# A change to a kernel

A Trainium2 kernel in raw Bass. Each change is traced through the code before it is run; then its result is given, and at the end why.

## The inputs

From the reference program:

~~~python
kernel_name = 'mk_conv_preact_d4_conv_nchw16_832dc0'
~~~

The reference program's inputs, by name, type and shape:

~~~text
x: float32 [8, 16, 512, 512]
L0_conv_w: float32 [16]
L0_conv_b: float32 [1]
L1_conv_w_real: float32 [16, 16, 3, 3]
L1_conv_w_imag: float32 [16, 16, 3, 3]
L1_conv_b_real: float32 [16]
L1_conv_b_imag: float32 [16]
L2_conv_weight_int8: float32 [16, 16, 3, 3]
L2_conv_scale_weight: float32 [16]
L2_conv_bias: float32 [16]
L3_conv_weight: float32 [16, 16, 3, 3]
~~~

## The kernel

This version passes the check below. Parts that the changes do not touch are left out, as marked.

~~~python
import concourse.bass as bass
from concourse import mybir
from contextlib import ExitStack
import numpy as np
C, H, W = 16, 512, 512
BANDS = 8
J = H // BANDS
P = 128
ITEMS = J + 1
HALF = W // 2
NE = HALF // 2 + 1
NO = HALF // 2
XH = NO + NE + 1
HB = BANDS // 2
# ... lines 15 to 17 left out
X_SCALE = 32.0
# ... lines 19 to 32 left out
def tables():
# ... lines 34 to 39 left out
    t["gmean2"] = ((c2[:, None] // 2 == c2[None, :] // 2) / 16.0).astype(np.float32)
    t["perm"] = ((s1[:, None] == 0) & (c1[:, None] == c2[None, :])).astype(np.float32)
    t["bandmask"] = (s1[:, None] == np.arange(BANDS)[None, :]).astype(np.float32)
# ... lines 43 to 92 left out
    for j in range(J):
        f = kappa * np.cos(2 * np.pi * (J * np.arange(BANDS) + j) / H)
        g = kappa * np.sin(2 * np.pi * (J * np.arange(BANDS) + j) / H)
        (fh, fl), (gh, gl) = halves(f), halves(g)
        one = np.full(BANDS, kappa, np.float16)
# ... lines 98 to 102 left out
    t["hi_rows"] = np.stack([e < 2, e == 2], 1).astype(np.float32)
    t["tapmask"] = np.stack([(s2[:, None] == np.arange(BANDS)[None, :] + a - 1) for a in range(3)], 1).astype(np.float32)
    return t
def wait_alone(eng, sem, value, passed):
    eng.wait_ge(sem, value)
    eng.sem_inc(passed, 1)
def program(nc, x, w0, b0, w1r, w1i, b1r, b1i, w2, sw2, b2, w3, out):
# ... lines 110 to 112 left out
    AX = mybir.AxisListType.X
    B = x.shape[0]
    consts = {k: nc.inline_tensor(v, name="c_" + k).ap() for k, v in tables().items()}
    gscr = nc.dram_tensor("row_weights", (ITEMS, P, GW), f16, kind="Internal").ap()
    x2s = nc.dram_tensor("after_layer1", (B, H, C, W), f32, kind="Internal").ap()
    ctx = ExitStack()
    with ctx:
# ... lines 120 to 123 left out
        def sem(name, c=ctx):
            return c.enter_context(nc.semaphore(name))
        X = sb("X", [P, J, 2, HALF])
        Xf = X[:, :, :, :].rearrange("p j a w -> p j (a w)")
        saved = sb("saved", [P, B, 3])
        ident = sb("ident", [P, P])
        chain = sem("dve_chain")
        links = [0]
        passed = sem("passed")
# ... lines 133 to 139 left out
        with ExitStack() as p1:
# ... lines 141 to 173 left out
            pE, pS = pP[:, 0], pP[:, 1]
            pair = pP[:, :].rearrange("p a w -> p (a w)")
            PAIRS = J // 2
            tables_in = sem("tables_in", p1)
            setup_in = sem("setup_in", p1)
            small_in, small_out = sem("small_in", p1), sem("small_out", p1)
            rstd_done, var_ready = sem("rstd_done", p1), sem("var_ready", p1)
            sum_x_done, sq_x_done = sem("sum_x_done", p1), sem("sq_x_done", p1)
            mix_ready = sem("mix_ready", p1)
            pair_done, pair_free = sem("pair_done", p1), sem("pair_free", p1)
            loaded = [sem(f"loaded{k}", p1) for k in range(4)]
            def image_view(b):
                return x[b].rearrange("c (s j) w -> s c j w", s=BANDS)
# ... lines 187 to 199 left out
            def mixing_scales(link):
# ... lines 201 to 203 left out
                nc.vector.sem_inc(small_in, 1)
            def mixing_bias(link, small_n):
                nc.vector.wait_ge(small_out, small_n + 1)
                link(nc.vector.tensor_tensor(bias_y[:, :], bias0[:, :], pS[:, 2:3], ALU.subtract))
                nc.vector.sem_inc(mix_ready, 1)
# ... lines 209 to 211 left out
            def quarter(dst, left, j, r, c, start, stop):
                return nc.tensor.matmul(dst[c * HP:(c + 1) * HP], left, Xf[r * HP:(r + 1) * HP, j], start=start, stop=stop)
# ... lines 214 to 220 left out
            with ExitStack() as p0:
                trig = sb("trig", [P, J, 3], f32, p0)
                bandmask = sb("bandmask", [P, BANDS], f32, p0)
# ... lines 224 to 245 left out
                image_in = [sem(f"image_in{c}", p0) for c in range(J // 4)]
                staged_0 = [sem(f"staged_0_{s}", p0) for s in range(4)]
                rows_made = sem("rows_made", p0)
                masks_ready = sem("masks_ready", p0)
                comp_ready = sem("comp_ready", p0)
                hi_ready = sem("hi_ready", p0)
                lo_ready = sem("lo_ready", p0)
                edge_ready = sem("edge_ready", p0)
                stored = [sem(f"rows_stored{k}", p0) for k in range(2)]
                edge_stored = sem("edge_stored", p0)
                first = [(t, consts[n]) for n, t in (
                    ("trig", trig), ("half_band", half_band), ("edgemask", edgemask))]
                loads = [(t, consts[n]) for n, t in (
# ... lines 259 to 266 left out
                def spread_lo(k, t):
                    return nc.gpsimd.tensor_tensor(
                        gbuf[:, k, t, 3 * GB:GW].rearrange("p (x s o) -> p x s o", s=HB, o=C),
                        comph[:, k, 1, t].rearrange("p (x o) -> p x o", o=C).unsqueeze(2).broadcast_to([P, 9, HB, C]),
                        maskh[:, :].unsqueeze(1).unsqueeze(3).broadcast_to([P, 9, HB, C]), ALU.mult)
                def whole(t):
                    return t[tuple(slice(None) for _ in t.shape)]
                with nc.Block() as block:
                    @block.sync
                    def _(sp):
                        def repeated(dst, src, done):
                            flat = whole(dst) if len(dst.shape) == 2 else whole(dst).rearrange("p a b o -> p (a b o)")
                            sp.dma_start(flat, src.unsqueeze(0).broadcast_to([BANDS, C, flat.shape[1]])).then_inc(done, 16)
                        for src, dst in ((w1r, vr), (w1i, vi)):
                            repeated(dst, src, tables_in)
                        for dst, src in first:
                            sp.dma_start(whole(dst), src).then_inc(tables_in, 16)
                        repeated(mix0c, w0, setup_in)
                        for dst, src in ((bre, b1r), (bim, b1i)):
                            sp.dma_start(whole(dst), src.rearrange("(c a) -> c a", a=1).unsqueeze(0).broadcast_to([BANDS, C, 1])).then_inc(setup_in, 16)
                        sp.dma_start(whole(bias0), b0.rearrange("(a n) -> a n", a=1).broadcast_to([P, 1])).then_inc(setup_in, 16)
                        for dst, src in loads:
                            sp.dma_start(whole(dst), src).then_inc(setup_in, 16)
# ... lines 290 to 303 left out
                    def _(act):
                        for c in range(J // 4):
                            act.dma_start(Xf[:, 4 * c:4 * c + 4], image_view(0)[:, :, 4 * c:4 * c + 4]).then_inc(image_in[c], 16)
                        def stream(p):
                            act.dma_start(stage_0[:, p % 4].rearrange("p (t w) -> p t w", t=2),
                                          image_view(1 % B)[:, :, 2 * p:2 * p + 2]).then_inc(staged_0[p % 4], 16)
# ... lines 310 to 319 left out
                        act.sem_inc(sum_x_done, 1)
                        act.sem_inc(sq_x_done, 1)
# ... lines 322 to 333 left out
                        for k in range(4):
                            act.sem_inc(loaded[k], 16 * (J // 4))
                    @block.vector
                    def _(dve):
                        for k in range(2):
                            dve.sem_inc(stored[k], 16)
# ... lines 340 to 347 left out
                        def put(dst, k, src, sign):
                            link(nc.vector.tensor_scalar(dst[:, :, k], src, float(sign), None, ALU.mult))
                        for k, src, sign in ((0, vi[:, 1], -1), (1, vr[:, 1], 1), (2, vi[:, 1], 1)):
                            put(base, k, src, sign)
                        for k, src, sign in ((0, sp_[:, 1], -1), (1, sp_[:, 0], 1), (2, sp_[:, 1], 1)):
                            put(wc, k, src, sign)
                        for k, src, sign in ((0, df_[:, 0], 1), (1, df_[:, 1], 1), (2, df_[:, 0], -1)):
                            put(ws, k, src, sign)
                        dve.sem_inc(masks_ready, 1)
# ... lines 357 to 385 left out
                        link(nc.vector.tensor_tensor(mix0[:, :].rearrange("p (s o) -> p s o", o=C),
                                                     mix0c[:, :].unsqueeze(1).broadcast_to([P, BANDS, C]),
                                                     bandmask[:, :].unsqueeze(2).broadcast_to([P, BANDS, C]), ALU.mult))
# ... lines 389 to 394 left out
                        variance(link, pS, 0)
# ... lines 396 to 398 left out
                        with dve.Fori(0, J // 4) as g:
                            for k in range(2):
                                y = pM[:, 2 * k:2 * k + 2].rearrange("p a w -> p (a w)")
                                dve.wait_ge(pair_done, g * 2 + k + 1)
                                nc.vector.tensor_reduce(ymax[:, bass.ds(g * 2 + k, 1)], y, AX, ALU.max)
                                nc.vector.tensor_reduce(ymin[:, bass.ds(g * 2 + k, 1)], y, AX, ALU.min).then_inc(pair_free, 1)
                        dve.wait_ge(stored[0], 16 * (J // 4 + 1))
                        for e, (a, re, im, sr, si) in enumerate(((0, vr, vi, 1, 1), (0, vi, vr, -1, 1),
                                                                 (2, vr, vi, 1, 1), (2, vi, vr, 1, -1))):
                            for k, src, sign in ((0, im[:, a], -si), (1, re[:, a], sr), (2, im[:, a], si)):
                                link(nc.vector.tensor_scalar(edge[:, e, :, k], src, float(sign), None, ALU.mult))
                        for e in range(4):
                            dst = edgef if e == 0 else edget
                            link(nc.vector.tensor_tensor(dst[:, :].rearrange("p (x s o) -> p x s o", s=HB, o=C),
                                                         edge[:, e].rearrange("p a b o -> p (a b) o").unsqueeze(2).broadcast_to([P, 9, HB, C]),
                                                         edgemask[:, e].unsqueeze(1).unsqueeze(3).broadcast_to([P, 9, HB, C]), ALU.mult))
# ... lines 415 to 418 left out
                        dve.sem_inc(edge_ready, 1)
                        links[0] = link.n
                    @block.tensor
                    def _(pe):
                        pe.sem_inc(pair_free, 1)
                        small(0, pS[:, 0:2], gmean1[:, :], mv[:, :])
                        small(1, pS[:, 2:3], mix0[:, :], rm[:, :])
# ... lines 426 to 441 left out
            with ExitStack() as pm:
# ... lines 443 to 486 left out
                def s_(n):
                    return sem(n, pm)
                stored = [s_(f"tile_stored{k}") for k in range(4)]
                gw_in = [s_(f"row_weights_in{k}") for k in range(4)]
                staged = [s_(f"staged{k}") for k in range(2)]
                y_done, lin_done, leaky_done, added_pool, added_dve = (
                    s_("y_done"), s_("lin_done"), s_("leaky_done"), s_("added_pool"), s_("added_dve"))
                rows_ready, edge_done, bn_done = s_("rows_ready"), s_("edge_done"), s_("bn_done")
                scale0_ready, sq_done = s_("scale0_ready"), s_("sq_done")
                sum_done = s_("sum_done")
                norm1_ready = s_("norm1_ready")
                xn_ready, fold_ready = s_("xn_ready"), s_("fold_ready")
                t_done, xt_hi, xt_lo = s_("t_done"), s_("xt_hi"), s_("xt_lo")
                f_done, xh_hi, xh_lo = s_("f_done"), s_("xh_hi"), s_("xh_lo")
                yt_done, yt_hi, yt_lo = s_("yt_done"), s_("yt_hi"), s_("yt_lo")
                zo_ready, x2_ready, sq2_done = s_("zo_ready"), s_("x2_ready"), s_("sq2_done")
                z_done, z_free, edge_hi, edge_ready = s_("z_done"), s_("z_free"), s_("edge_hi"), s_("edge_ready")
                even_done = s_("even_done")
                tile_stats = s_("tile_stats")
                pads_ready = s_("pads_ready")
# ... lines 507 to 518 left out
                def _(sp):
                    for k in range(4):
                        sp.sem_inc(stored[k], 16)
                    def row_weights(b, u, k):
# ... lines 523 to 527 left out
                        sp.dma_start(back[:, k], consts["back"][u]).then_inc(gw_in[k], 16)
                    def store(b, j, k, n):
                        wait_alone(sp, stored[k], (b * (J // 4) + n + 1) * 16, passed)
                        sp.wait_ge(x2_ready, b * J + j + 1)
                        sp.dma_start(x2s[b].rearrange("(s j) c w -> j s c w", s=BANDS)[j], Xf[:, j]).then_inc(stored[k], 16)
                    def load(b, j, k, n, more):
                        wait_alone(sp, loaded[k], (b * (J // 4) + n) * 16, passed)
                        wait_alone(sp, tile_stats, (b - 1) * J + j + 1, passed)
                        wait_alone(sp, sq2_done, (b - 1) * J + j + 1 + 4, passed)
                        wait_alone(sp, stored[k], ((b - 1) * (J // 4) + n + 2) * 16, passed)
                        if more:
                            sp.dma_start(Xf[:, j], image_view(b)[:, :, j]).then_inc(loaded[k], 16)
                        else:
                            sp.dma_start(Xf[:, j], x2s[0].rearrange("(j s) c w -> (s c) j w", s=BANDS)[:, j]).then_inc(loaded[k], 16)
# ... lines 542 to 545 left out
                    def turn(b, n, k, g, more, last):
# ... lines 547 to 550 left out
                        if 4 <= n < J + 4 if isinstance(n, int) else True:
                            load(b + 1, n - 4, k, g - 1, more)
# ... lines 553 to 567 left out
                    if B > 2:
                        with sp.Fori(0, B - 2) as b:
                            image(b, True, False)
                    if B > 1:
                        image(B - 2, True, True)
                    image(B - 1, False, True)
                    for k in range(4):
                        sp.wait_ge(stored[k], 16 * (B * J // 4 + 1))
                    for k in range(4):
                        sp.wait_ge(loaded[k], (B + 1) * (J // 4) * 16)
                @block.gpsimd
                def _(pool):
                    nc.gpsimd.memset(xh[:, :, :, :, :], 0.0).then_inc(pads_ready, 1)
                    pool.wait_ge(pads_ready, 1)
# ... lines 582 to 600 left out
                    with pool.Fori(0, B) as b:
# ... lines 602 to 619 left out
                def _(act):
                    def leaky(b, g, k):
                        dst = pM[:, k] if k == 2 else rl[:, k]
# ... lines 623 to 625 left out
                        nc.scalar.activation(dst, pM[:, k], ACT.Relu, bias=relu_b[:, :],
# ... lines 627 to 665 left out
                    def step(b, i, k4, on, more=False, g=None):
# ... lines 667 to 674 left out
                        if on(1):
                            act.wait_ge(f_done, b * ITEMS + i)
                            scale = (EDGE_XH_SCALE / F_SCALE if isinstance(i, int) and i == 1
                                     else XH_SCALE / (X_SCALE * F_SCALE))
# ... lines 679 to 694 left out
                    act.wait_ge(pads_ready, 1)
                    act.sem_inc(sq_done, 2)
                    act.sem_inc(added_pool, 3)
                    act.sem_inc(sq2_done, 4)
# ... lines 699 to 722 left out
                    if B > 2:
                        with act.Fori(0, B - 2) as b:
                            image(b, True)
                    for b in range(max(B - 2, 0), B):
                        act.sem_inc(sum_x_done, PAIRS)
                        act.sem_inc(sq_x_done, PAIRS)
                        image(b, False)
                @block.tensor
                def _(pe):
                    pe.sem_inc(z_done, Z_CREDIT)
                    def next_pair(b, p):
# ... lines 734 to 736 left out
                        mix_pair(p, pE, pS)
# ... lines 738 to 757 left out
                    def three(dst, left, right, first=False, last=False):
                        for n, (p, q) in enumerate(((0, 0), (0, 1), (1, 0))):
                            m = nc.tensor.matmul(dst, left(p), right(q), start=first and n == 0, stop=last and n == 2)
# ... lines 761 to 825 left out
                    pe.wait_ge(pads_ready, 1)
                    with pe.Fori(0, B) as b:
                        n = b * SMALL + 2
                        small(n, pS[0:2, 0:P], ext[:, :], ident[:, :])
                        small(n + 1, pS[:, 0:2], ext_rows[:, :], ident[0:2, 0:2])
# ... lines 831 to 838 left out
                        small(n + 2, pS[:, 0:1], gmean_dc[:, :], rows[:, 1:2])
                        small(n + 3, pS[:, 1:2], gmean1[:, :], mv[:, 1:2])
                        for i in range(ITEMS + 3):
                            step(b, i, i % 4, lambda n, i=i: 0 <= i - n < ITEMS)
                            if i == 5:
                                small(n + 4, pS[:, 0:2], gmean1[:, :], mv[:, :])
                            if i == 10:
                                small(n + 5, pS[:, 2:3], mix0[:, :], rm[:, :])
# ... lines 847 to 856 left out
                def _(dve):
                    def pair_max(b, p):
                        dve.wait_ge(pair_done, (b + 1) * PAIRS + p + 1)
                        nc.vector.tensor_reduce(ymax[:, bass.ds(p, 1)], pair, AX, ALU.max)
                    def pair_min(b, p):
                        nc.vector.tensor_reduce(ymin[:, bass.ds(p, 1)], pair, AX, ALU.min).then_inc(pair_free, 1)
                    def extremes(link, top, bottom):
                        link(nc.vector.tensor_reduce(ext[:, 0:1], top[:, :], AX, ALU.max))
                        link(nc.vector.tensor_reduce(lk[:, 0:1], bottom[:, :], AX, ALU.min))
# ... lines 866 to 877 left out
                    def even_part(link, b, u, k):
# ... lines 879 to 890 left out
                        else:
                            j = u - 1
                            dve.wait_ge(zo_ready, b * J + u)
                            nc.vector.scalar_tensor_tensor(out=X[:, j], in0=pZ[:, 0:HALF].unsqueeze(1).broadcast_to([P, 2, HALF]),
                                                           scalar=1.0 / (Y_SCALE * I_SCALE), in1=X[:, j], op0=ALU.mult, op1=ALU.add,
                                                           accum_out=sum2[:, bass.ds(j, 1)]).then_inc(z_free, 1)
                    def step(link, b, i, k, on, p=None):
# ... lines 898 to 907 left out
                        if whole_tile:
                            j = i - 6
                            dve.wait_ge(x2_ready, b * J + j + 1)
                            nc.vector.tensor_reduce(tmax[:, bass.ds(j, 1)], Xf[:, j], AX, ALU.max)
                        if on(1):
                            dve.wait_ge(xh_hi, q + i)
                            scale = (EDGE_XH_SCALE / F_SCALE if isinstance(i, int) and i == 1
                                     else XH_SCALE / (X_SCALE * F_SCALE))
# ... lines 916 to 920 left out
                        if whole_tile:
                            nc.vector.tensor_reduce(tmin[:, bass.ds(j, 1)], Xf[:, j], AX, ALU.min).then_inc(tile_stats, 1)
# ... lines 923 to 930 left out
                    dve.wait_ge(pads_ready, 1)
                    N_IMAGE = 59
                    for b in range(B):
# ... lines 934 to 939 left out
                        link(nc.vector.tensor_reduce(ext_row[:, :], pS[0:2, 0:P].rearrange("p (s c) -> p c s", s=BANDS), AX, ALU.max))
                        nc.vector.tensor_copy(ext_rows[:, :].rearrange("p (s c) -> p s c", s=BANDS),
                                              ext_row[:, :].unsqueeze(1).broadcast_to([2, BANDS, C])).then_inc(small_in, 1)
                        dve.wait_ge(small_out, n + 2)
                        nc.vector.tensor_tensor(lk[:, 0:1], pS[:, 0:1], bias_y[:, :], ALU.add)
                        link(nc.vector.scalar_tensor_tensor(out=lk[:, 1:2], in0=pS[:, 1:2], scalar=-1.0, in1=bias_y[:, :],
# ... lines 946 to 950 left out
                        link(nc.vector.reciprocal(sc0[:, :], den[:, :]))
# ... lines 952 to 961 left out
                        dve.sem_inc(scale0_ready, 1)
# ... lines 963 to 978 left out
                        link(nc.vector.tensor_reduce(var[:, 0:1], sq1[:, :, :].rearrange("p k g -> p (k g)"), AX, ALU.add))
# ... lines 980 to 985 left out
                        variance(link, pS, n + 3, mean_x[:, 0:1])
# ... lines 987 to 992 left out
                        link(nc.vector.tensor_scalar(rs1[:, :], rstd[:, :], X_SCALE, None, ALU.mult))
                        link(nc.vector.tensor_scalar(bs1[:, :], rm[:, :], -X_SCALE, None, ALU.mult))
                        link(nc.vector.scalar_tensor_tensor(out=bse[:, :], in0=rm[:, :], scalar=-float(H), in1=plain_slot[:, :],
                                                            op0=ALU.mult, op1=ALU.mult))
                        dve.sem_inc(norm1_ready, 1)
                        for i in range(LAG + 1):
                            step(link, b, i, i % 2, lambda n, i=i: 0 <= i - n < ITEMS)
                            if i == 2:
                                wait_alone(dve, sum_x_done, (b + 1) * PAIRS + 1, passed)
                                link(nc.vector.tensor_reduce(mv[:, 0:1], sum_x[:, :], AX, ALU.add))
                                wait_alone(dve, sq_x_done, (b + 1) * PAIRS + 1, passed)
                                link(nc.vector.tensor_reduce(mv[:, 1:2], sq_x[:, :], AX, ALU.add))
                                nc.vector.tensor_scalar(mv[:, :], mv[:, :], 1.0 / (J * W), None, ALU.mult).then_inc(small_in, 1)
                            if i == 6:
                                variance(link, pS, n + 4)
# ... lines 1008 to 1015 left out
                        dve.sem_inc(passed, 1)
# ... lines 1017 to 1023 left out
                        link(nc.vector.tensor_reduce(mv[:, 0:1], sum2[:, :], AX, ALU.add))
# ... lines 1025 to 1027 left out
                        link(nc.vector.tensor_reduce(var[:, 0:1], sq2[:, :], AX, ALU.add))
                        nc.vector.tensor_scalar(mv[:, 1:2], var[:, 0:1], 1.0 / (J * W), None, ALU.mult).then_inc(small_in, 1)
                        variance(link, pT, n + 6)
                        scaled_mean(link, b * 3 + 3)
                        link(nc.vector.tensor_tensor(gm[:, 0:1], gm[:, 0:1], mean_1[:, 0:1], ALU.add))
                        extremes(link, tmax, tmin)
                        nc.vector.tensor_tensor(lk[:, 1:2], ext[:, 0:1], gm[:, 0:1], ALU.subtract)
                        link(nc.vector.tensor_tensor(lk[:, 0:1], gm[:, 0:1], lk[:, 0:1], ALU.subtract))
                        link(nc.vector.tensor_tensor(lk[:, 0:1], lk[:, 0:1], lk[:, 1:2], ALU.max))
                        nc.vector.tensor_copy(saved[:, b, 0:1], gm[:, 0:1])
                        nc.vector.tensor_copy(saved[:, b, 1:2], rstd[:, :])
                        link(nc.vector.tensor_tensor(saved[:, b, 2:3], lk[:, 0:1], rstd[:, :], ALU.mult))
                        for p in range(PAIRS - 3, PAIRS):
                            pair_max(b, p)
                            pair_min(b, p)
                        assert link.n == N_IMAGE, link.n
                    links[0] += B * N_IMAGE
# ... lines 1045 to 1051 stand in the diff
            ones = sb("ones", [1, P], f32, p2)
            half_pow = sb("half_pow2", [P, 1], f32, p2)
            taps2 = sb("taps2", [P, 3, P], f16, p2)
            halo2 = sb("halo2", [96, P], f16, p2)
            taps3 = sb("taps3", [P, 3, 2, P], f16, p2)
            halo3 = sb("halo3", [HALO3, 3, P], f16, p2)
            bias2 = sb("bias2", [P, 1], f32, p2)
            wscale2 = sb("wscale2", [P, 1], f32, p2)
            oscale2 = sb("oscale2", [P, 1], f32, p2)
            per_chan = sb("per_chan", [P, B, 3], f32, p2)
            qscale = sb("qscale", [P, B], f32, p2)
            qbias = sb("qbias", [P, B], f32, p2)
            amax = sb("amax", [P, 2], f32, p2)
            arow = sb("arow", [1, 2], f32, p2)
            qstep = sb("qstep", [P, 2], f32, p2)
            pS = ps("pS2", [P, W], p2)
            with ExitStack() as p0:
                w2c = sb("w2c", [P, 3, 3, C], f32, p0)
                w3c = sb("w3c", [P, 3, 3, C], f32, p0)
                tapmask = sb("tapmask", [P, 3, BANDS], f32, p0)
                acc = sb("acc", [P, 3, P], f32, p0)
                tmp = sb("tmp", [P, 3, P], f32, p0)
                hs2 = sb("hs2", [96, P], f32, p0)
                hs3 = sb("hs3", [HALO3, 3, P], f32, p0)
# ... lines 1076 to 1081 stand in the diff
                with nc.Block() as block:
                    @block.sync
                    def _(sp):
                        n = 0
# ... lines 1086 to 1101 stand in the diff
                        for d in range(3):
# ... lines 1103 to 1111 stand in the diff
                        nc.vector.memset(hs2[:, :], 0.0)
                        nc.vector.memset(hs3[:, :, :], 0.0)
# ... lines 1114 to 1134 stand in the diff
                        link(nc.vector.tensor_tensor(hs3[:, :], hs3[:, :], hs3h[:, :], ALU.subtract))
# ... lines 1136 to 1163 stand in the diff
                scaled = sb("scaled", [P, 4, W], f32, pm)
                unused = sb("unused2", [P, 2, W], mybir.dt.bfloat16, pm)
                sum3 = sb("sum3", [P, J], f32, pm)
                sq3 = sb("sq3", [P, J], f32, pm)
                q = sb("q", [P, RING, W + 2], f16, pm)
                qhalo = sb("qhalo", [6 * C, RING, W + 2], f16, pm)
                zero = sb("zero", [3 * C, W], f16, pm)
                one_col = sb("one_col", [P, 1], f32, pm)
                xn = sb("xn3", [P, 2, W + 2], f32, pm)
                xs = sb("xs3", [P, 3, RING, W + 2], f16, pm)
                xhalo = sb("xhalo", [HALO3, RING, W + 2], f16, pm)
                wrap = sb("wrap", [3 * C, W + 2], f16, pm)
                result = sb("result", [P, 4, W], f32, pm)
                mv = sb("mv2", [P, 2], f32, pm)
                gm = sb("gm2", [P, 2], f32, pm)
                var = sb("var2", [P, 2], f32, pm)
                rstd = sb("rstd2", [P, 1], f32, pm)
                rs3 = sb("rs3", [P, 1], f32, pm)
                bs3 = sb("bs3", [P, 1], f32, pm)
                pC2 = ps("pC2", [P, 4, W], pm)
                pC3 = ps("pC3", [P, 2, W], pm)
# ... lines 1185 to 1190 stand in the diff
                stats_in, stats_out, var_ready, rstd_done, norm3_ready = (
                    s_("stats2_in"), s_("stats2_out"), s_("var2_ready"), s_("rstd2_done"), s_("norm3_ready"))
                xn_ready, pads3_ready, hi_ready, lo_ready, conv3_done, x4_ready = (
                    s_("xn3_ready"), s_("pads3_ready"), s_("hi3_ready"), s_("lo3_ready"), s_("conv3_done"), s_("x4_ready"))
                xhalo_in = [s_(f"xhalo_in{k}") for k in range(4)]
                wrap_in = s_("wrap_in")
                out_stored = [s_(f"out_stored{k}") for k in range(4)]
                loaded2 = [s_(f"loaded2_{k}") for k in range(2)]
                CONV2_CREDIT = RING - 1
                OUT_SCALE3 = 1.0 / (X_SCALE * W_SCALE)
                TURNS = DELAY + J + 7
                def live(n, lo, hi):
                    return not isinstance(n, int) or lo <= n < hi
# ... lines 1204 to 1213 left out
                def _(sp):
                    for k in range(4):
                        sp.sem_inc(out_stored[k], 16)
# ... lines 1217 to 1235 left out
                    def halos3(b, t, k):
                        src = (k - 1) % RING
                        sp.wait_ge(lo_ready, b * ITEMS + t)
                        sp.wait_ge(hi_ready, b * ITEMS + t)
                        if isinstance(t, int) and t == 1:
                            sp.dma_start(xhalo[0:3 * C, 1], xs[P - C:P, :, 1]).then_inc(xhalo_in[0], 16)
                            return
                        past = (k - 3) % RING
                        sp.dma_start(two(xhalo[3 * C:6 * C], past, 2 * W + 4), rows(0, src)).then_inc(xhalo_in[past // 2], 16)
                        if isinstance(t, int) and t == 3:
                            sp.dma_start(wrap[:, :], xs[0:C, :, 2]).then_inc(wrap_in, 16)
                        if isinstance(t, int) and t == J + 1:
                            sp.dma_start(xhalo[0:3 * C, 0], xs[P - C:P, :, 0]).then_inc(xhalo_in[0], 16)
                            sp.wait_ge(wrap_in, (b + 1) * 16)
                            sp.dma_start(xhalo[3 * C:6 * C, 0], wrap[:, :]).then_inc(xhalo_in[0], 16)
                        else:
                            sp.dma_start(two(xhalo[0:3 * C], src, 2 * W + 4), rows(P - C, src)).then_inc(xhalo_in[src // 2], 16)
                    def store(b, v, k):
                        tile, slot = v - 1, (k - 9) % 4
                        sp.wait_ge(x4_ready, b * J + v)
                        sp.dma_start(out[b].rearrange("c (j s) w -> j s c w", s=BANDS)[tile], result[:, slot]).then_inc(out_stored[slot], 16)
                    for k in range(2):
                        sp.sem_inc(loaded2[k], 16 * (J // 4))
                    def both(b, c3, c2):
                        def step(t, k, g):
                            if c2 and k % 2 == 0 and live(t, DELAY, DELAY + J + 1):
                                halos2(b + 1, t - DELAY, k)
                            if c3 and k % 2 == 1 and live(t, 1, J + 2):
                                halos3(b, t, k)
                            if c3 and live(t, 9, J + 9):
                                store(b, t - 8, k)
                        return step
                    turns(sp, both(-1, False, True), DELAY)
                    if B > 1:
                        with sp.Fori(0, B - 1) as b:
                            turns(sp, both(b, True, True), 0)
                    turns(sp, both(B - 1, True, False), 0)
                    for k in range(4):
# ... lines 1274 to 1283 stand in the diff
                        nc.gpsimd.tensor_tensor(xn[:, k, W + 1:W + 2], xn[:, k, 1:2], one_col[:, :],
                                                ALU.mult).then_inc(pads3_ready, 1)
                    with pool.Fori(0, B) as b:
                        pool.wait_ge(var_ready, b + 1)
                        nc.gpsimd.tensor_tensor(rstd[:, :], var[:, 1:2], half_pow[:, :], ALU.pow).then_inc(rstd_done, 1)
                        circular(b, 0, 0)
                        with pool.Fori(0, J // RING) as g:
                            for k in range(RING):
                                circular(b, g * RING + k + 1, (k + 1) % 2)
                @block.scalar
                def _(act):
                    def scale2(b, w, k, g):
                        if k % 2 == 0:
                            wait_alone(act, loaded2[k % 4 // 2], (b * (J // 4) + 2 * g - 3 + k // 4 + 1) * 16, passed)
                        if not (isinstance(w, int) and w < 4):
                            wait_alone(act, q_ready, b * J + w - 3, passed)
                        nc.scalar.activation(scaled[:, k % 4], Xf[:, w], ACT.Identity, bias=qbias[:, bass.ds(b, 1)],
                                             scale=qscale[:, bass.ds(b, 1)]).then_inc(scaled_ready, 1)
                    def square3(b, j, k):
                        act.wait_ge(sq3_done, b * J + j + 1)
                        act.wait_ge(x3_ready, b * J + j + 1)
                        nc.scalar.activation(unused[:, k % 2], Xf[:, j], ACT.Square, bias=bias2[:, :],
# ... lines 1306 to 1312 left out
                    def high(b, i, k):
# ... lines 1314 to 1316 left out
                        nc.scalar.activation(xs[:, 0:3:2, k], xn[:, (k - 1) % 2].unsqueeze(1).broadcast_to([P, 2, W + 2]), ACT.Copy).then_inc(hi_ready, 1)
                    def load(b, w, k, g):
                        slot = (k - 10) % 4 // 2
                        wait_alone(act, x4_ready, (b - 1) * J + w + 2, passed)
                        wait_alone(act, loaded2[slot], (b * (J // 4) + 2 * g - 3 + (k + 2) // 4) * 16, passed)
                        act.dma_start(Xf[:, bass.ds(w, 2)],
                                     x2s[b].rearrange("(j s) c w -> (s c) j w", s=BANDS)[:, bass.ds(w, 2)]).then_inc(loaded2[slot], 16)
                    def both(b, c3, c2):
                        def step(t, k, g):
# ... lines 1326 to 1332 left out
                            if c3 and c2 and k % 2 == 0 and live(t, 10, J + 10):
                                load(b + 1, t - 10, k, g)
# ... lines 1335 to 1337 left out
                    act.wait_ge(pads_ready, PADS2)
                    act.sem_inc(sq3_done, 2)
                    turns(act, both(-1, False, True), DELAY)
                    if B > 1:
                        with act.Fori(0, B - 1) as b:
                            act.wait_ge(norm3_ready, b + 1)
                            turns(act, both(b, True, True), 0)
                    act.wait_ge(norm3_ready, B)
                    turns(act, both(B - 1, True, False), 0)
                @block.tensor
                def _(pe):
                    pe.sem_inc(conv2_done, CONV2_CREDIT)
                    def conv2(b, w, k, g):
# ... lines 1351 to 1353 left out
                        done = w // RING if isinstance(w, int) else g - 3 + (k + 7) // 8
                        pe.wait_ge(qhalo_in[m], b * (32 * (J // RING) + (16 if m in (0, 3) else 0)) + 32 * (done + 1) + fixed)
# ... lines 1356 to 1361 left out
                    def conv3(b, v, k, g):
                        slot, own, bank = (k + 2) % RING, (k + 3) % RING, pC3[:, k % 2]
                        m = slot // 2
                        done = v // RING if isinstance(v, int) else g + (k - 6) // 8
                        pe.wait_ge(xhalo_in[m], 32 * (b * (9 if m == 0 else 8) + done + 1))
# ... lines 1367 to 1372 left out
                        for d in range(3):
                            mm = nc.tensor.matmul(bank, halo3[:, d], xhalo[:, slot, d:d + W], start=False, stop=d == 2)
                        mm.then_inc(conv3_done, 1)
                    def stats(b):
                        pe.wait_ge(stats_in, b + 1)
                        nc.tensor.matmul(pS[:, 0:2], gmean2[:, :], mv[:, :], start=True, stop=True).then_inc(stats_out, 1)
                    def both(b, c3, c2):
                        def step(t, k, g):
                            w, v = t - DELAY - 5, t - 6
                            if c2 and live(w, 0, J):
                                conv2(b + 1, w, k, g)
                            if c3 and live(v, 1, J + 1):
                                conv3(b, v, k, g)
# ... lines 1386 to 1391 stand in the diff
                            turns(pe, both(b, True, True), 0)
                            stats(b + 1)
                    turns(pe, both(B - 1, True, False), 0)
                @block.vector
                def _(dve):
                    N_IMAGE = 7
                    def clip(b, w, k):
                        dve.wait_ge(scaled_ready, b * J + w + 1)
                        nc.vector.tensor_scalar(scaled[:, k % 4], scaled[:, k % 4], 127.0, -127.0, ALU.min, ALU.max).then_inc(clipped, 1)
                    def quant(b, w, k):
                        dve.wait_ge(clipped, b * J + w + 1)
                        dve.wait_ge(conv2_done, b * J + w + 1)
                        nc.vector.tensor_scalar(q[:, (k + 5) % RING, 1:W + 1], scaled[:, k % 4], MAGIC, -MAGIC, ALU.add,
                                                ALU.add).then_inc(q_ready, 1)
                    def update(b, w, k):
                        dve.wait_ge(conv2_done, b * J + w + 1 + CONV2_CREDIT)
                        nc.vector.scalar_tensor_tensor(out=Xf[:, w], in0=pC2[:, (k - 2) % 4], scalar=oscale2[:, :], in1=Xf[:, w],
# ... lines 1409 to 1434 left out
                    def stats(b):
                        link = Chain(links[0] + b * N_IMAGE)
                        wait_alone(dve, x3_ready, (b + 1) * J, passed)
                        link(nc.vector.tensor_reduce(mv[:, 0:1], sum3[:, :], AX, ALU.add))
                        wait_alone(dve, sq3_done, (b + 1) * J + 2, passed)
                        link(nc.vector.tensor_reduce(mv[:, 1:2], sq3[:, :], AX, ALU.add))
                        link(nc.vector.scalar_tensor_tensor(out=mv[:, 0:1], in0=mv[:, 0:1], scalar=1.0 / (J * W), in1=bias2[:, :],
                                                            op0=ALU.mult, op1=ALU.add))
                        nc.vector.tensor_scalar(mv[:, 1:2], mv[:, 1:2], 1.0 / (J * W), None, ALU.mult).then_inc(stats_in, 1)
                        dve.wait_ge(stats_out, b + 1)
                        link(nc.vector.tensor_copy(gm[:, :], pS[:, 0:2]))
                        link(nc.vector.scalar_tensor_tensor(out=var[:, 0:1], in0=gm[:, 0:1], scalar=gm[:, 0:1], in1=gm[:, 1:2],
                                                            op0=ALU.mult, op1=ALU.subtract))
                        nc.vector.tensor_scalar(var[:, 1:2], var[:, 0:1], -1.0, 1e-5, ALU.mult, ALU.add).then_inc(var_ready, 1)
                        nc.vector.tensor_tensor(gm[:, 0:1], gm[:, 0:1], bias2[:, :], ALU.subtract)
                        dve.wait_ge(rstd_done, b + 1)
                        link(nc.vector.tensor_scalar(rs3[:, :], rstd[:, :], X_SCALE, None, ALU.mult))
                        link(nc.vector.scalar_tensor_tensor(out=bs3[:, :], in0=rs3[:, :], scalar=-1.0, in1=gm[:, 0:1],
# ... lines 1453 to 1459 stand in the diff
                    if B > 1:
                        with dve.Fori(0, B - 1) as b:
                            turns(dve, both(b, True, True), 0)
                            stats(b + 1)
                    turns(dve, both(B - 1, True, False), 0)
_INS = ["x", "w0", "b0", "w1r", "w1i", "b1r", "b1i", "w2", "sw2", "b2", "w3"]
def layouts(i):
    def spectrum(w):
        return np.ascontiguousarray(np.transpose(w, (0, 2, 3, 1))[:, ::-1, ::-1]).reshape(C, 144)
    w = np.asarray(i["L0_conv_w"])
    return {
        "x": np.asarray(i["x"]),
        "w0": np.ascontiguousarray(np.stack([np.roll(w, o) for o in range(C)]).T),
# ... lines 1473 to 1478 left out
        "sw2": np.asarray(i["L2_conv_scale_weight"]),
        "b2": np.asarray(i["L2_conv_bias"]),
# ... lines 1481 to 1497 left out
~~~

## The check

Each version is built for the chip and then run in the instruction-level simulator with its race detector on. The run must end, and the outputs must be finite and agree with the reference within bounds. A version can fail by a data race, a semaphore race, a deadlock, NaN or inf, wrong values, a read of memory that it has not written, or a refusal by the build. The simulator fills memory that was never written with NaN and refuses most reads of bytes that still belong to an earlier tile.

## Change 1, to the kernel above

~~~diff
--- before.py
+++ after.py
@@ -1045,7 +1045,7 @@
         RING = 8
         DELAY = 12
         HALO3 = 6 * C + 2
-        PADS2 = 4
+        PADS2 = 3
         with ExitStack() as p2:
             gmean2 = sb("gmean2", [P, P], f32, p2)
             perm = sb("perm", [P, P], f32, p2)
@@ -1076,6 +1076,7 @@
                 hs3h = sb("hs3h", [HALO3, 3, P], f16, p0)
                 hi_rows = sb("hi_rows", [HALO3, 2], f32, p0)
                 in_ = sem("setup2_in", p0)
+                taps_in = sem("setup2_taps_in", p0)
                 zeroed = sem("zeroed", p0)
                 to_pe = sem("setup2_to_pe", p0)
                 from_pe = sem("setup2_from_pe", p0)
@@ -1086,16 +1087,16 @@
                         def load(dst, src):
                             nonlocal n
                             n += 16
-                            sp.dma_start(dst, src).then_inc(in_, 16)
-                        load(gmean2[:, :], consts["gmean2"])
+                            sp.dma_start(dst, src).then_inc(done, 16)
+                        done = taps_in
                         load(perm[:, :], consts["perm"])
+                        load(wscale2[:, :], sw2.rearrange("(c a) -> c a", a=1).unsqueeze(0).broadcast_to([BANDS, C, 1]))
                         load(tapmask[:, :, :], consts["tapmask"])
                         for dst, src in ((w2c, w2), (w3c, w3)):
                             load(dst[:, :].rearrange("p b a o -> p (b a o)"),
                                  src.rearrange("c b a o -> c (b a o)").unsqueeze(0).broadcast_to([BANDS, C, 144]))
-                        for dst, src in ((bias2, b2), (wscale2, sw2)):
-                            load(dst[:, :], src.rearrange("(c a) -> c a", a=1).unsqueeze(0).broadcast_to([BANDS, C, 1]))
-                        load(hi_rows[:, :], consts["hi_rows"])
+                        done = in_
+                        n = 0
                         sp.wait_ge(zeroed, 1)
                         load(hs2[0:3 * C, 0:C], w2[:, :, 0])
                         load(hs2[3 * C:6 * C, P - C:P], w2[:, :, 2])
@@ -1103,9 +1104,12 @@
                             load(hs3[0:3 * C, d, 0:C], w3[:, d, 0].unsqueeze(1).broadcast_to([C, 3, C]))
                             load(hs3[3 * C:6 * C, d, P - C:P], w3[:, d, 2].unsqueeze(1).broadcast_to([C, 3, C]))
                         load(hs3[6 * C:HALO3, 1], b2.rearrange("(a n) -> a n", a=1).unsqueeze(1).broadcast_to([2, BANDS, C]))
+                        load(bias2[:, :], b2.rearrange("(c a) -> c a", a=1).unsqueeze(0).broadcast_to([BANDS, C, 1]))
+                        load(gmean2[:, :], consts["gmean2"])
+                        load(hi_rows[:, :], consts["hi_rows"])
                         sp.wait_ge(in_, n)
-                        sp.sem_inc(in_, 1)
-                    n_in = 16 * (3 + 4 + 1 + 9) + 1
+                    n_taps = 16 * 5
+                    n_in = 16 * (9 + 3)
                     @block.vector
                     def _(dve):
                         link = Chain(links[0])
@@ -1114,21 +1118,40 @@
                         nc.vector.memset(ones[:, :], 1.0)
                         link(nc.vector.memset(half_pow[:, :], -0.5))
                         dve.sem_inc(zeroed, 1)
-                        dve.wait_ge(in_, n_in)
+                        link(nc.vector.tensor_reduce(amax[:, 0:1], saved[:, :, 2], AX, ALU.max))
+                        dve.sem_inc(to_pe, 1)
+                        dve.wait_ge(from_pe, 1)
+                        link(nc.vector.tensor_reduce(arow[:, 0:1], pS[0:1, 0:P], AX, ALU.max))
+                        link(nc.vector.tensor_scalar(arow[:, 1:2], arow[:, 0:1], 2.0 ** -7, None, ALU.mult))
+                        dve.sem_inc(to_pe, 1)
+                        dve.wait_ge(from_pe, 2)
+                        link(nc.vector.tensor_copy(qstep[:, 0:1], pS[:, 256:257]))
+                        link(nc.vector.reciprocal(qstep[:, 1:2], qstep[:, 0:1]))
+                        dve.sem_inc(to_pe, 1)
+                        dve.wait_ge(taps_in, n_taps)
+                        def over_taps(w, a):
+                            return w[:, :, a].unsqueeze(2).broadcast_to([P, 3, BANDS, C])
+                        def over_columns(a):
+                            return tapmask[:, a].unsqueeze(1).unsqueeze(3).broadcast_to([P, 3, BANDS, C])
                         for w, hi, lo in ((w2c, taps2[:, :, :], None), (w3c, taps3[:, :, 0, :], taps3[:, :, 1, :])):
-                            for d in range(3):
-                                for a in range(3):
-                                    dst = acc if a == 0 else tmp
-                                    link(nc.vector.tensor_tensor(dst[:, d].rearrange("p (s o) -> p s o", o=C),
-                                                                 w[:, d, a].unsqueeze(1).broadcast_to([P, BANDS, C]),
-                                                                 tapmask[:, a].unsqueeze(2).broadcast_to([P, BANDS, C]), ALU.mult))
-                                    if a:
-                                        link(nc.vector.tensor_tensor(acc[:, d], acc[:, d], tmp[:, d], ALU.add))
+                            for a in range(3):
+                                dst = acc if a == 0 else tmp
+                                link(nc.vector.tensor_tensor(dst[:, :].rearrange("p d (s o) -> p d s o", o=C),
+                                                             over_taps(w, a), over_columns(a), ALU.mult))
+                                if a:
+                                    link(nc.vector.tensor_tensor(acc[:, :], acc[:, :], tmp[:, :], ALU.add))
                             if lo is not None:
                                 link(nc.vector.tensor_scalar(acc[:, :], acc[:, :], W_SCALE, None, ALU.mult))
                             link(nc.vector.tensor_copy(hi, acc[:, :]))
                             if lo is not None:
                                 link(nc.vector.tensor_tensor(lo, acc[:, :], hi, ALU.subtract))
+                        dve.wait_ge(from_pe, 3)
+                        link(nc.vector.tensor_tensor(oscale2[:, :], wscale2[:, :], qstep[:, 0:1], ALU.mult))
+                        link(nc.vector.tensor_copy(per_chan[:, :, :].rearrange("p b n -> p (b n)"), pS[:, 384:384 + 3 * B]))
+                        link(nc.vector.tensor_scalar(qscale[:, :], per_chan[:, :, 1], qstep[:, 1:2], None, ALU.mult))
+                        link(nc.vector.scalar_tensor_tensor(out=qbias[:, :], in0=per_chan[:, :, 0], scalar=-1.0, in1=qscale[:, :],
+                                                            op0=ALU.mult, op1=ALU.mult))
+                        dve.wait_ge(in_, n_in)
                         link(nc.vector.tensor_copy(halo2[:, :], hs2[:, :]))
                         link(nc.vector.tensor_scalar(hs3[:, :], hs3[:, :], W_SCALE, None, ALU.mult))
                         link(nc.vector.tensor_copy(hs3h[:, :], hs3[:, :]))
@@ -1136,28 +1159,15 @@
                         link(nc.vector.tensor_scalar(hs3[:, :], hs3[:, :], hi_rows[:, 1:2], None, ALU.mult))
                         link(nc.vector.scalar_tensor_tensor(out=halo3[:, :], in0=hs3h[:, :], scalar=hi_rows[:, 0:1],
                                                             in1=hs3[:, :], op0=ALU.mult, op1=ALU.add))
-                        link(nc.vector.tensor_reduce(amax[:, 0:1], saved[:, :, 2], AX, ALU.max))
-                        dve.sem_inc(to_pe, 1)
-                        dve.wait_ge(from_pe, 1)
-                        link(nc.vector.tensor_reduce(arow[:, 0:1], pS[0:1, 0:P], AX, ALU.max))
-                        link(nc.vector.tensor_scalar(arow[:, 1:2], arow[:, 0:1], 2.0 ** -7, None, ALU.mult))
-                        dve.sem_inc(to_pe, 1)
-                        dve.wait_ge(from_pe, 3)
-                        link(nc.vector.tensor_copy(qstep[:, 0:1], pS[:, 256:257]))
-                        link(nc.vector.reciprocal(qstep[:, 1:2], qstep[:, 0:1]))
-                        link(nc.vector.tensor_tensor(oscale2[:, :], wscale2[:, :], qstep[:, 0:1], ALU.mult))
-                        link(nc.vector.tensor_copy(per_chan[:, :, :].rearrange("p b n -> p (b n)"), pS[:, 384:384 + 3 * B]))
-                        link(nc.vector.tensor_scalar(qscale[:, :], per_chan[:, :, 1], qstep[:, 1:2], None, ALU.mult))
-                        link(nc.vector.scalar_tensor_tensor(out=qbias[:, :], in0=per_chan[:, :, 0], scalar=-1.0, in1=qscale[:, :],
-                                                            op0=ALU.mult, op1=ALU.mult))
                         links[0] += link.n
                     @block.tensor
                     def _(pe):
-                        pe.wait_ge(in_, n_in)
                         pe.wait_ge(to_pe, 1)
                         nc.tensor.matmul(pS[0:1, 0:P], amax[:, 0:1], ident[:, :], start=True, stop=True).then_inc(from_pe, 1)
                         pe.wait_ge(to_pe, 2)
                         nc.tensor.matmul(pS[:, 256:257], ones[:, :], arow[:, 1:2], start=True, stop=True).then_inc(from_pe, 1)
+                        pe.wait_ge(to_pe, 3)
+                        pe.wait_ge(taps_in, n_taps)
                         nc.tensor.matmul(pS[:, 384:384 + 3 * B], perm[:, :], saved[:, :, :].rearrange("p b n -> p (b n)"),
                                          start=True, stop=True).then_inc(from_pe, 1)
             with ExitStack() as pm:
@@ -1185,6 +1195,7 @@
                 def s_(n):
                     return sem(n, pm)
                 pads_ready = s_("pads2_ready")
+                ones_ready = s_("ones2_ready")
                 scaled_ready, clipped, q_ready, conv2_done, x3_ready, sq3_done = (
                     s_("scaled_ready"), s_("clipped"), s_("q_ready"), s_("conv2_done"), s_("x3_ready"), s_("sq3_done"))
                 qhalo_in = [s_(f"qhalo_in{k}") for k in range(4)]
@@ -1274,10 +1285,12 @@
                         sp.wait_ge(out_stored[k], (B * (J // 4) + 1) * 16)
                 @block.gpsimd
                 def _(pool):
-                    nc.gpsimd.memset(q[:, :, :], 0.0).then_inc(pads_ready, 1)
+                    nc.gpsimd.memset(q[:, :, 0:W + 2:W + 1], 0.0).then_inc(pads_ready, 1)
                     nc.gpsimd.memset(zero[:, :], 0.0).then_inc(pads_ready, 1)
                     nc.gpsimd.memset(one_col[:, :], 1.0).then_inc(pads_ready, 1)
                     pool.wait_ge(pads_ready, PADS2)
+                    nc.gpsimd.memset(xhalo[6 * C:HALO3], X_SCALE).then_inc(ones_ready, 1)
+                    pool.wait_ge(ones_ready, 1)
                     def circular(b, i, k):
                         pool.wait_ge(xn_ready, b * ITEMS + i + 1)
                         nc.gpsimd.tensor_tensor(xn[:, k, 0:1], xn[:, k, W:W + 1], one_col[:, :], ALU.mult)
@@ -1386,6 +1399,7 @@
                         return step
                     pe.wait_ge(pads_ready, PADS2)
                     turns(pe, both(-1, False, True), DELAY)
+                    pe.wait_ge(ones_ready, 1)
                     stats(0)
                     if B > 1:
                         with pe.Fori(0, B - 1) as b:
@@ -1453,7 +1467,6 @@
                                                             op0=ALU.mult, op1=ALU.mult))
                         dve.sem_inc(norm3_ready, 1)
                         assert link.n == N_IMAGE, link.n
-                    nc.vector.memset(xhalo[6 * C:HALO3], X_SCALE).then_inc(pads_ready, 1)
                     dve.wait_ge(pads_ready, PADS2)
                     turns(dve, both(-1, False, True), DELAY)
                     stats(0)
~~~

### Trace

1. The diff, hunk by hunk.
   - `PADS2` goes from 4 to 3.
   - A semaphore `taps_in` is added in `p0`.
   - SP's loads are split: `perm`, `wscale2`, `tapmask`, `w2c`, `w3c` count on `taps_in`. The `hs2`/`hs3` loads plus `bias2`, `gmean2`, `hi_rows` count on `in_`. The trailing `sp.sem_inc(in_, 1)` goes, and `n_taps`, `n_in` are redefined.
   - DVE takes the `amax`/`arow`/`qstep` part first, then taps (one instruction over all three d), then `oscale2`/`per_chan`/`qscale`/`qbias`, then `halo2`/`halo3`.
   - PE drops `in_`, and gains `to_pe` 3 and `taps_in` before its third matmul, all in bank `pS2`.
   - A semaphore `ones_ready` is added in `pm`.
   - Pool's memset of `q` covers only two columns, and Pool takes over the memset of `xhalo[6 * C:HALO3]`. PE waits `ones_ready` before `stats(0)`, and the DVE memset goes.

2. Do the load counts agree with the waits? On `taps_in`: perm, wscale2, tapmask, w2c, w3c are five loads, 80, and `n_taps = 16 * 5` is 80. On `in_`: two `hs2` loads, `for d in range(3)` with two each gives six, one `b2` row, then bias2, gmean2, hi_rows. That is 12, so 192, equal to `n_in = 16 * (9 + 3)`. SP's own `n` is reset by `n = 0` after the taps loads, so `sp.wait_ge(in_, n)` also asks 192. `done` is assigned in the enclosing function before the first `load` call. The DMA page of the Trainium skill warns that an intermediate value on a shared semaphore says nothing about which bytes landed; both waits are for the full totals, so no other set of increments can meet them.

3. Can SP or DVE wait in a circle? SP issues five loads, then waits `zeroed` 1. DVE raises it with `dve.sem_inc(zeroed, 1)` right after its memsets and before any wait on SP. DVE then goes `to_pe` 1, waits `from_pe` 1; PE waits only `to_pe` 1 and runs. DVE raises 2, waits `from_pe` 2; PE's second matmul gives 2. DVE raises 3 before waiting on taps; PE needs 3 and 80, runs matmul three, `from_pe` 3. DVE's later `dve.wait_ge(from_pe, 3)` passes. No cycle.

4. Does any PSUM access collide in `pS2`? All three outputs share one 2 KiB bank: columns 0..127, 256, and 384 onward. The PSUM page says two engines must be kept apart by bank and quadrant, not by address. DVE's read of `pS[0:1, 0:P]` is linked before `to_pe` 2. Its read of `pS[:, 256:257]` is linked, then the reciprocal is linked, then `to_pe` 3; only after that does PE write column 384. The `per_chan` copy follows `from_pe` 3, after which PE writes no more in this block. The earlier form had matmuls two and three back to back with one wait for 3; the new third credit is exactly what keeps the new early read apart. `start=True` clears bits, not data, and nothing accumulates across the three.

5. Are PE's operands written, now that it no longer waits `in_`? `amax[:, 0:1]` is linked before `to_pe` 1. `ident` belongs to the outer context. `ones` is memset before the linked `half_pow` memset and before `to_pe` 2. `perm` is covered by `taps_in` 80, `saved` by the previous block. The body of `Chain` is left out, but its use before `sem_inc` here is the form printed elsewhere in the kernel.

6. Are the merged tap operands the same product? `w[:, :, a]` of `[P, 3, 3, C]` is `[P, 3, C]`; `unsqueeze(2)` and broadcast give `[P, 3, 8, 16]` indexed (d, s, o) = w[d, a, o], the same indices as `w[:, d, a]`. `tapmask[:, a]` is `[P, 8]`, becoming `[P, 1, 8, 1]` and then `[P, 3, 8, 16]`. The destination splits 128 into 8 times 16. Three free dimensions on DVE `tensor_tensor` with zero steps appear in the printed edge code with `[P, 9, HB, C]`, so the operand form is accepted. For a = 0 `acc` is written whole; a = 1 and 2 go through `tmp` and add, each linked. For `w3c`, `acc` is overwritten only after the linked copy to `taps2`. The sum order is unchanged.

7. Do moved consumers have their data? `oscale2` needs `wscale2`, on `taps_in`, and `qstep`. `halo2`, `hs3`, `hi_rows` come after `dve.wait_ge(in_, n_in)`. `bias2` and `gmean2` are used only in the next block, and SP and DVE both wait 192 first. `hs2`/`hs3` loads still follow `zeroed`. `links[0] += link.n` follows the new number of links by itself.

8. Does the `PADS2` wait still hold? Pool alone now increments `pads_ready`, three times: `q`, `zero`, `one_col`. Waits for 3 in Pool, ACT, PE and DVE need all three. DVE's memset and its increment both go, so none is left over.

9. Who writes `xhalo` partitions 96 and 97 before conv3 reads them? Pool's `memset(xhalo[6 * C:HALO3], X_SCALE)`, SBUF only, two partitions of one Q7 core. SP's DMAs write `xhalo[0:3 * C]` and `[3 * C:6 * C]`, disjoint. PE's first conv3 comes in the turns with c3 true; `turns(pe, both(-1, False, True), DELAY)` has c3 false, and `pe.wait_ge(ones_ready, 1)` follows it, before `stats(0)`. One increment, waited for 1. Pool waits it too, then goes to `circular`. Ordered.

10. Does anything read the interior of `q` before `quant`? `0:W + 2:W + 1` is 0:514:513, columns 0 and 513 in all eight slots; `quant` writes `1:W + 1`, columns 1..512. Together every column of a quantized slot is written, and `quant` follows `pads_ready` in DVE order. Readers are `conv2` and `halos2`, whose bodies are left out. `conv2`'s printed wait has a `fixed` part, which shows some one-time DMA into `qhalo`; whether its source is `zero`, the pad columns or a whole slot of `q` is not printed. A source with an unwritten interior would be a read of memory that it has not written. The separate `zero` tile of width W suggests that the zero rows have their own source. No printed line reads an unwritten byte of `q`.

11. Weighing: counts, PSUM order, operands and `xhalo` all close on printed lines. The riskiest new access is the read of `q` by the unseen halo copies; on the printed lines it is closed by `quant` writing `1:W + 1` beside the two memset columns. The next riskiest is the early read of `pS[:, 256:257]`, closed by `pe.wait_ge(to_pe, 3)`. The forecast is a pass, with a read of unwritten memory as the likeliest alternative.

Verdict before the run: it passes the check (chance of passing: 84 in 100).

### Result

The version passed the check. It also gave the right result on a Trainium2 chip.

## Why change 1 passed

A near version failed with a data race:

~~~text
PsumBankConflict: PSUM bank conflict (core 0): PE WRITE(pS2) and the earlier DVE READ(pS2) both use PSUM bank 0, partitions 0-31, and nothing orders them: the earlier instruction is DVE instruction #6003 and engine PE is only synchronized with DVE instructions through #6002.
Prior Instruction I-18085 : DVE TensorCopy wait:S[setup2_from_pe]>=2 out=[dt.float32@qstep_set:[[2, 128], [1, 1]]] in=[dt.float32@pS2_set+256:[[512, 128], [1, 1]]]  update:S[dve_chain]++1
[cut]
~~~

From that version to this one:

~~~diff
--- before.py
+++ after.py
@@ -1128,4 +1128,5 @@
                         link(nc.vector.tensor_copy(qstep[:, 0:1], pS[:, 256:257]))
                         link(nc.vector.reciprocal(qstep[:, 1:2], qstep[:, 0:1]))
+                        dve.sem_inc(to_pe, 1)
                         dve.wait_ge(taps_in, n_taps)
                         def over_taps(w, a):
@@ -1166,4 +1167,5 @@
                         pe.wait_ge(to_pe, 2)
                         nc.tensor.matmul(pS[:, 256:257], ones[:, :], arow[:, 1:2], start=True, stop=True).then_inc(from_pe, 1)
+                        pe.wait_ge(to_pe, 3)
                         pe.wait_ge(taps_in, n_taps)
                         nc.tensor.matmul(pS[:, 384:384 + 3 * B], perm[:, :], saved[:, :, :].rearrange("p b n -> p (b n)"),
@@ -1287,6 +1289,7 @@
                     nc.gpsimd.memset(zero[:, :], 0.0).then_inc(pads_ready, 1)
                     nc.gpsimd.memset(one_col[:, :], 1.0).then_inc(pads_ready, 1)
+                    pool.wait_ge(pads_ready, PADS2)
                     nc.gpsimd.memset(xhalo[6 * C:HALO3], X_SCALE).then_inc(ones_ready, 1)
-                    pool.wait_ge(pads_ready, PADS2)
+                    pool.wait_ge(ones_ready, 1)
                     def circular(b, i, k):
                         pool.wait_ge(xn_ready, b * ITEMS + i + 1)
~~~

The change reads `pS[:, 256:257]` earlier than before. The kernel before it waited `dve.wait_ge(from_pe, 3)` first, so the third matmul had already ended. Now DVE reads after `dve.wait_ge(from_pe, 2)`, while PE still has to write `pS[:, 384:384 + 3 * B]`. The message places both accesses in PSUM bank 0, so disjoint columns do not help. The deciding rule comes from the PSUM page and the message: accesses by two engines to one bank and quadrant must be ordered.

What orders them is the pair `dve.sem_inc(to_pe, 1)`, after the linked copy and the linked reciprocal, and `pe.wait_ge(to_pe, 3)` before the matmul. The near version lacked both; the Pool lines that also differ touch no PSUM. Its third matmul waited only `taps_in`, which SP's DMAs raise and which says nothing about DVE. The message names the reader: DVE instruction #6003, a TensorCopy from `pS2_set+256` into `qstep_set`, waiting `setup2_from_pe` at 2, with PE synchronized only through #6002. It names the writer only as a PE write to `pS2`; that it is the third matmul follows from the code, since that wait needs PE's second matmul and the block has only one matmul after it.

This version passed the check and gave the right result on the chip. The near version on a chip is not run.

The trace in hindsight. The forecast was right. Step 4 decided it: it saw one bank shared by all three matmuls and the read of column 256 moved ahead of the third, and closed it with the third credit; step 3 showed that the credit makes no cycle. Step 11 ranked the unseen readers of `q` above this access, while the near version failed at this access. Step 10 rested on the left-out halo and conv2 lines, and steps 4 and 5 on the unprinted body of `Chain`. The pass settles, for this run, that no unwritten byte of `q` was read and that the merged tap operands build and give right values.

To carry over. When a PSUM read is moved ahead of a later matmul into the same bank and quadrant, check that this matmul waits for the read itself; disjoint columns, or a DMA semaphore that says nothing about the reading engine, do not order the two.
